# A change to a kernel

A Trainium2 kernel in raw Bass. Each change is traced through the code before it is run; then its result is given, and at the end why.

## The inputs

The reference program's inputs, by name, type and shape:

~~~text
x: float32 [3327, 512]
adj: int32 [3327, 3327]
L0_gnn_w_self: float32 [512, 512]
L0_gnn_w_neigh: float32 [512, 512]
L1_gnn_W: float32 [512, 512]
L1_gnn_a: float32 [256, 1]
L2_gnn_W_lin: float32 [512, 512]
L2_gnn_attn_w: float32 [128]
L3_gnn_W_self: float32 [512, 512]
L3_gnn_b_self: float32 [512]
L3_gnn_W_nb: float32 [512, 512]
L3_gnn_b_nb: float32 [512]
L3_gnn_W_comb: float32 [1024, 512]
L3_gnn_b_comb: float32 [512]
~~~

## The kernel

This version passes the check below. Parts that the changes do not touch are left out, as marked.

~~~python
import concourse.bass as bass
from concourse import mybir
from contextlib import ExitStack
P = 128
N, D = 3327, 512
T = (N + P - 1) // P
NP = T * P
TAIL = N - (T - 1) * P
SPLIT = 120
K = D // P
HALF = NP // 2
CT = 4
CW = CT * P
# ... lines 14 to 27 left out
class Chain:
    def __init__(self, eng, sem, per_step=0, step=0):
        self.eng, self.sem, self.at, self.per, self.n = eng, sem, step * per_step, per_step, 0
# ... lines 31 to 36 left out
def warm(t):
    return t >= 2
def in_pairs(n, body):
    for t in range(n):
        body(t, t % 2)
# ... lines 42 to 49 left out
class Layer0Inputs:
    def __init__(self, nc, ctx, x, adj, w):
        def sb(name, shape, dt=F32):
            return ctx.enter_context(nc.sbuf_tensor("l0_" + name, shape, dt, side="right"))
        def sem(name):
            return ctx.enter_context(nc.semaphore("l0_" + name))
        self.x, self.adj, self.w = x, adj, w
        self.rows = [sb(f"rows{i}", [P, HALF], I32) for i in range(2)]
# ... lines 58 to 62 left out
        self.xin = [sb(f"xin{i}", [P, D]) for i in range(2)]
        self.consts_in, self.x0_in = sem("consts_in"), sem("x0_in")
        self.folds_stored = sem("folds_stored")
        self.rows_in = [sem(f"rows_in{i}") for i in range(2)]
        self.x_in = [sem(f"x_in{i}") for i in range(2)]
# ... lines 68 to 76 left out
def weights_block(nc, w, scr, ident, ones, first, done_with):
    with ExitStack() as ctx:
        def sb(name, shape, dt=F32):
            return ctx.enter_context(nc.sbuf_tensor("w_" + name, shape, dt))
        def sem(name):
            done_with.append(nc.alloc_semaphore("w_" + name))
            return done_with[-1]
        folded = ["L3_gnn_W_self", "L3_gnn_W_nb"]
        turned = ["L0_gnn_w_self", "L2_gnn_W_lin"]
# ... lines 86 to 90 left out
        fold = [sb(f"fold{i}", [P, K, D]) for i in range(2)]
# ... lines 92 to 94 left out
        bias = sb("bias", [P, D])
# ... lines 96 to 109 left out
        block = ctx.enter_context(nc.Block())
        @block.sync
        def _(sp):
            def rows(ap):
# ... lines 114 to 134 left out
        def _(act):
            tail = (T - 1) * P
            x0_in = w["x"][0:tail, 0:1].rearrange("(t p) a -> p (t a)", p=P)
            with nc.allow_non_contiguous_dma("the first column of x, a row of it to a partition"):
                act.dma_start(x0col[:, 0:T - 1], x0_in).then_inc(x0col_in, 16)
                act.wait_ge(x0col_zero, 1)
                for lo, hi in ((0, SPLIT), (SPLIT, TAIL)):
                    act.dma_start(x0col[lo:hi, T - 1:T], w["x"][tail + lo:tail + hi, 0:1]).then_inc(x0col_in, 16)
            for c in range(NCH):
                w0 = chunk_tiles(c) * P
                act.wait_ge(x0_done, c + 1)
                nc.scalar.copy(first.x0row[:, c * CW:c * CW + w0], px0[c % 2][:, 0:w0]).then_inc(first.x0_in, 1)
        @block.gpsimd
        def _(pool):
            pc = Chain(pool, pool_chain)
            pc(nc.gpsimd.memset(ident[:], 0.0))
            pc(nc.gpsimd.affine_select(out=ident[:], in_=ident[:], compare_op=ALU.not_equal, fill=1.0,
                                       base=0, pattern=[[-1, P]], channel_multiplier=1))
            nc.gpsimd.memset(ones[:], 1.0).then_inc(consts, 1)
            pool.wait_ge(bcol_in, 2 * 16)
            for i in range(2):
                last = nc.gpsimd.tensor_copy(bwide[:, i * K:(i + 1) * K, :],
                                             bcol[:, i, :].unsqueeze(2).to_broadcast([P, K, P]))
            last.then_inc(wide_ready, 1)
        @block.tensor
        def _(pe):
# ... lines 161 to 212 left out
        def _(dve):
# ... lines 214 to 232 left out
def layer0_block(nc, x, adj, first, scr, ident, adjT, h, scores, degree, hmean, ones):
    H, d = 4, 128
    with ExitStack() as ctx:
        def sb(name, shape, dt=F32):
            return ctx.enter_context(nc.sbuf_tensor("l0_" + name, shape, dt))
        def pb(name, shape, dt=F32):
            return ctx.enter_context(nc.psum_tensor("l0_" + name, shape, dt))
        def sem(name):
            return ctx.enter_context(nc.semaphore("l0_" + name))
        rows, x0row, w0, w1, avec, nrow, xin = (
            first.rows, first.x0row, first.w0, first.w1, first.avec, first.nrow, first.xin)
        consts_in, x0_in, rows_in, x_in = first.consts_in, first.x0_in, first.rows_in, first.x_in
        rows_bf = [sb(f"rows_bf{i}", [P, HALF], BF16) for i in range(2)]
        identb = sb("identb", [P, P], BF16)
        xT = sb("xT", [P, K, P])
# ... lines 248 to 261 left out
        p_x, p_y, p_x1, p_h = pb("px", [P, D]), pb("py", [P, D]), pb("px1", [P, D]), pb("ph", [P, D])
# ... lines 263 to 267 left out
        px_done, xT_ready, y_done = sem("px_done"), sem("xT_ready"), sem("y_done")
# ... lines 269 to 276 left out
        x_t = x[0:(T - 1) * P, :].rearrange("(t p) c -> t p c", p=P)
        x1_t = scr["x1"].rearrange("(t p) c -> t p c", p=P)
        tail = (T - 1) * P
        block = ctx.enter_context(nc.Block())
        @block.sync
        def _(sp):
            def body(t, b):
# ... lines 284 to 311 left out
        def _(pool):
# ... lines 313 to 335 left out
            def body(j, b):
                if exists(j + 1):
                    degrees(j + 1, 1 - b)
                if exists(j - 1):
                    late(j - 1, 1 - b)
# ... lines 341 to 344 left out
        def _(pe):
# ... lines 346 to 385 left out
            def body(j, b):
                if exists(j + 1):
                    columns(j + 1, 0)
                if exists(j):
                    project0(j)
                if exists(j - 1):
                    transpose1(j - 1, 1 - b)
                if exists(j + 1):
                    columns(j + 1, 1)
                    transpose0(j + 1, 1 - b)
                if exists(j - 1):
                    project1(j - 1)
# ... lines 398 to 401 left out
        def _(act):
# ... lines 403 to 440 left out
            def body(j, b):
# ... lines 442 to 463 left out
        def _(dve):
# ... lines 465 to 526 left out
            def body(j, b):
                if exists(j + 2):
                    sums(j + 2, b, 0)
                if exists(j - 2):
                    head_scores(j - 2)
                if exists(j):
                    norm(j, b)
                if exists(j + 2):
                    sums(j + 2, b, 1)
                if exists(j):
                    scale(j, b)
                if j == T - 3:
                    nc.vector.memset(xin[1][96:P, :], 0.0).then_inc(last_pad, 1)
            skewed(body)
            head_scores(T - 1)
class Attention:
    def __init__(self, nc, ctx, tag, H, x_old, x_new, rho_rows, ident, h, scores, extra, mean):
        self.nc, self.ctx, self.tag, self.H, self.d = nc, ctx, tag, H, D // H
        self.ident, self.h, self.scores, self.extra, self.mean = ident, h, scores, extra, mean
        self.rho_rows = rho_rows
        self.x_in_t = x_old.rearrange("(t p) c -> t p c", p=P)
        self.x_out_t = x_new.rearrange("(t p) c -> t p c", p=P)
        self.parts = [(i, min(P, H * T - i)) for i in range(0, H * T, P)]
        sb, sem = self.sb, self.sem
        self.Bj, self.qj, self.rho = sb("Bj", [P, T, H]), sb("qj", [P, T, H]), sb("rho", [P, H, T])
        self.smax, self.smax_all = sb("smax", [P, H]), sb("smax_all", [P, H])
        self.rden = sb("rden", [P, CT, H])
        self.xin = [sb(f"xin{i}", [P, D]) for i in range(2)]
# ... lines 555 to 564 left out
        self.x_in = [sem(f"x_in{i}") for i in range(2)]
        self.x_out = [sem(f"x_out{i}") for i in range(2)]
# ... lines 567 to 570 left out
    def sb(self, name, shape, dt=F32):
        return self.ctx.enter_context(self.nc.sbuf_tensor(self.tag + name, shape, dt))
    def sem(self, name):
        return self.ctx.enter_context(self.nc.semaphore(self.tag + name))
    def vector_factors(self, dve):
        nc, H, scores = self.nc, self.H, self.scores
# ... lines 577 to 606 left out
    def scalar_exps(self, act):
        nc, H, scores = self.nc, self.H, self.scores
# ... lines 609 to 631 left out
        nc, H, d = self.nc, self.H, self.d
# ... lines 633 to 641 left out
        nc, H, d, z, e, rl = self.nc, self.H, self.d, self.z, self.e, self.rl
# ... lines 643 to 696 left out
class Projection2:
    STORED = AT1[-2]
    def __init__(self, nc, ctx, layer1, free_bank, attn_w, w2t, ident, h, scores):
        self.nc, self.layer1, self.ident, self.h, self.scores = nc, layer1, ident, h, scores
        self.H, self.d, self.attn_w, self.w2t, self.x_t = 8, 64, attn_w, w2t, layer1.x_out_t
        def sb(name, shape):
            return ctx.enter_context(nc.sbuf_tensor("p2_" + name, shape, F32))
        def pb(name):
            return ctx.enter_context(nc.psum_tensor("p2_" + name, [P, D], F32))
        def sem(name):
            return ctx.enter_context(nc.semaphore("p2_" + name))
        self.w2, self.avec, self.prod = sb("w2", [P, K, D]), sb("avec", [P, 2 * self.d]), sb("prod", [P, 2 * D])
        self.xin = [sb(f"xin{i}", [P, D]) for i in range(2)]
        self.xT = [sb(f"xT{i}", [P, K, P]) for i in range(2)]
        self.p_x, self.p_h = [free_bank, pb("px1")], [pb("ph0"), pb("ph1")]
        self.consts_in, self.px_done, self.xT_ready, self.h_done, self.h_ready, self.prod_ready, self.score_done = (
            sem(n) for n in ("consts_in", "px_done", "xT_ready", "h_done", "h_ready", "prod_ready", "score_done"))
        self.x_in = [sem(f"x_in{i}") for i in range(2)]
# ... lines 715 to 731 left out
    def tensor(self, pe):
        nc, p_x, p_h, xin, xT = self.nc, self.p_x, self.p_h, self.xin, self.xT
        pe.wait_ge(self.consts_in, 32)
        def transposes(t, b):
            pe.wait_ge(self.x_in[b], 8 * (t - b) + 16)
            if warm(t):
                pe.wait_ge(self.xT_ready, t - 1)
            for k in range(K):
                last = nc.tensor.transpose(p_x[b][:, k * P:(k + 1) * P], xin[b][:, k * P:(k + 1) * P], self.ident[:])
            last.then_inc(self.px_done, 1)
        def project(t, b):
            pe.wait_ge(self.xT_ready, t + 1)
# ... lines 744 to 748 left out
        def body(t, b):
            transposes(t, b)
            if not (t == 0):
                project(t - 1, 1 - b)
        in_pairs(T, body)
        project(T - 1, 1)
    def vector(self, dve):
        nc, H, d, h, prod = self.nc, self.H, self.d, self.h, self.prod
# ... lines 757 to 771 left out
        def body(t, b):
            dve.wait_ge(self.px_done, t + 1)
            if warm(t):
                dve.wait_ge(self.h_done, t - 1)
            nc.vector.tensor_copy(self.xT[b][:].rearrange("p k c -> p (k c)"), self.p_x[b][:]).then_inc(self.xT_ready, 1)
            if warm(t):
                head_scores(t - 2)
            if not (t == 0):
                copy_h(t - 1, 1 - b)
        dve.wait_ge(self.consts_in, 32)
# ... lines 782 to 785 left out
def attention1_block(nc, scr, ident, adjT, h, h_next, scores, empty, hmean, attn_w):
    H, d = 4, 128
    W = 4
    banks = [(0, 3), (3, 1)]
    with ExitStack() as ctx:
        A = Attention(nc, ctx, "a1_", H, scr["x1"], scr["x2"], scr["rho"], ident, h, scores, empty, hmean)
        wgt = [A.sb(f"wgt{i}", [P, CW]) for i in range(W)]
        rho_b = [A.sb(f"rho_b{i}", [P, CW]) for i in range(2)]
        att = [A.sb(f"att{i}", [P, CT, H, d + 1]) for i in range(2)]
        acc = [[ctx.enter_context(nc.psum_tensor(f"a1_acc{s}_{k}", [P, D], F32)) for k in range(2)]
# ... lines 796 to 798 left out
        w_ready, w_free, att_ready = A.sem("w_ready"), A.sem("w_free"), A.sem("att_ready")
        P2 = Projection2(nc, ctx, A, p_rho, attn_w, scr["w2t"], ident, h_next, scores)
        block = ctx.enter_context(nc.Block())
        @block.sync
        def _(sp):
            A.sync_rho(sp)
            def chunk(c):
                w = SIZE1[c]
                for head in range(H):
                    if c > 0 or head >= 2:
                        sp.wait_ge(w_ready, T * (H * c + head - 1))
# ... lines 810 to 819 left out
        def _(dve):
# ... lines 821 to 824 left out
            for c in range(NCH):
                w, i0 = SIZE1[c] * P, AT1[c] * P
                for head in range(H):
                    dve.wait_ge(rho_in[head % 2], 32 * c + 16 * (head // 2) + 16)
                    for j in range(T):
                        n = T * (H * c + head) + j
                        dve.wait_ge(w_free, n + 1)
                        nc.vector.scalar_tensor_tensor(
                            out=wgt[n % W][:, 0:w], in0=rho_b[head % 2][:, 0:w], scalar=A.qj[:, j, head:head + 1],
                            in1=adjT[:, j, i0:i0 + w], op0=ALU.max, op1=ALU.mult).then_inc(w_ready, 1)
# ... lines 835 to 837 left out
        def _(pe):
            A.tensor_rho(pe, p_rho)
            for c in range(NCH):
                for head in range(H):
                    bank = acc[head % 2]
                    for j in range(T):
# ... lines 844 to 850 left out
                        pe.wait_ge(w_ready, n + 1)
                        for m, (i0, cnt) in enumerate(banks):
                            for i in range(i0, min(i0 + cnt, SIZE1[c])):
                                last = nc.tensor.matmul(
                                    bank[m][:, (i - i0) * (d + 1):(i - i0 + 1) * (d + 1)],
# ... lines 856 to 860 left out
        def _(pool):
            A.pool_top(pool)
            for c in range(NCH):
                pool.wait_ge(att_ready, H * c + H)
                A.pool_denominators(pool, att[c % 2], c, AT1[c], SIZE1[c])
                for i in range(SIZE1[c]):
                    A.pool_tile(pool, att[c % 2], AT1[c] + i, i)
        @block.scalar
        def _(act):
            A.scalar_exps(act)
            A.scalar_scale(act)
            for c in range(NCH):
                for head in range(H):
                    act.wait_ge(w_free, W + T * (H * c + head + 1))
                    for m, (i0, cnt) in enumerate(banks):
                        cnt = min(i0 + cnt, SIZE1[c]) - i0
                        if cnt > 0:
                            last = nc.scalar.copy(att[c % 2][:, i0:i0 + cnt, head, :],
                                                  acc[head % 2][m][:, 0:cnt * (d + 1)].rearrange("p (n c) -> p n c", c=d + 1))
                    last.then_inc(att_ready, 1)
                    if c > 0 and head < SIZE1[c - 1]:
                        A.scalar_tile(act, AT1[c - 1] + head)
            for i in range(SIZE1[NCH - 1]):
# ... lines 884 to 890 stand in the diff
            return ctx.enter_context(nc.sbuf_tensor("f2_" + name, shape, F32))
        def sem(name):
# ... lines 893 to 899 stand in the diff
                             "rho_stored", "chain"))
    def vector(self, dve, bank):
        nc, H, scores = self.nc, self.H, self.scores
        sj, si = scores[:, :, H:2 * H], scores[:, :, 0:H]
        nc.vector.reduce_max(self.smax[:], sj.rearrange("p t h -> p h t"), AX.X).then_inc(self.smax_ready, 1)
        dve.wait_ge(self.smax_all_ready, 1)
        top = self.smax_all[:].unsqueeze(1).to_broadcast([P, T, H])
        nc.vector.tensor_tensor(si, si, top, ALU.add).then_inc(self.chain, 1)
# ... lines 908 to 911 left out
        for i, (r0, n) in enumerate(self.parts):
            dve.wait_ge(self.rhoT_done, len(self.parts))
            nc.vector.tensor_copy(self.rows[0:n, i * P:(i + 1) * P],
                                  bank[0:n, i * P:(i + 1) * P]).then_inc(self.rhoT_out, 1)
        dve.wait_ge(self.exps_ready, 3)
    def tensor(self, pe, bank):
        pe.wait_ge(self.exps_ready, 1)
        flat = self.rho[:].rearrange("p h t -> p (h t)")
        for i, (r0, n) in enumerate(self.parts):
            self.nc.tensor.transpose(bank[0:n, i * P:(i + 1) * P], flat[:, r0:r0 + n],
                                     self.ident[:]).then_inc(self.rhoT_done, 1)
        pe.wait_ge(self.rhoT_out, len(self.parts))
    def sync(self, sp):
        sp.wait_ge(self.rhoT_out, len(self.parts))
        for i, (r0, n) in enumerate(self.parts):
            sp.dma_start(self.rho_rows[r0:r0 + n, :], self.rows[0:n, i * P:(i + 1) * P]).then_inc(self.rho_stored, 16)
        sp.wait_ge(self.rho_stored, 16 * len(self.parts))
    def scalar(self, act):
        nc, H, scores = self.nc, self.H, self.scores
        act.wait_ge(self.args_ready, 2)
        nc.scalar.activation(self.rho[:].rearrange("p h t -> p t h"), scores[:, :, 0:H], ACT.Exp).then_inc(self.exps_ready, 1)
        nc.scalar.activation(self.Bj[:], scores[:, :, H:2 * H], ACT.Exp).then_inc(self.exps_ready, 1)
        nc.scalar.activation(self.qj[:], scores[:, :, H:2 * H], ACT.Exp, scale=SLOPE - 1.0).then_inc(self.exps_ready, 1)
    def pool(self, pool):
# ... lines 936 to 942 stand in the diff
    G = 4
    C = HT * 32
    W = 4
    U = 2 * H
    with ExitStack() as ctx:
        def sb(name, shape, dt=F32):
# ... lines 949 to 969 stand in the diff
         normed_ready, normed_out) = (
            sem(n) for n in ("const_ready", "hB0_ready", "hB_ready", "w_ready", "w_used", "acc_read",
                             "turned_ready", "turned_read", "link", "normed_ready", "normed_out"))
        (r_ready, var_ready, rstd_ready, tile_done, act_link) = (
# ... lines 974 to 986 stand in the diff
            F.sync(sp)
            by_head = scr["rho"].rearrange("(h t) p -> h (t p)", h=H)
            for u in range(U):
                half, head = u // H, u % H
                if u >= 2:
                    sp.wait_ge(w_ready, T * (u - 1))
                sp.dma_start(rho_b[u % 2][:], by_head[head, half * FD:(half + 1) * FD].partition_broadcast(P)
                             ).then_inc(rho_in[u % 2], 16)
                for k in first_half_tiles(u):
                    if k == 0:
                        sp.wait_ge(normed_out, 16 * H)
                    if k >= 2:
# ... lines 999 to 1014 stand in the diff
            nc.vector.memset(mhalf[:], -0.5)
            nc.vector.memset(epsc[:], EPS).then_inc(const_ready, 1)
            F.vector(dve, bank)
            nc.vector.tensor_tensor(h[:, :, 0, :], h[:, :, 0, :], F.Bj[:, :, 0:1].to_broadcast([P, T, d + 1]),
                                    ALU.mult).then_inc(hB0_ready, 1)
            def turn(u, k):
                if k == 0:
                    dve.wait_ge(w_used, T * (u + 1))
                    if u >= 1:
                        dve.wait_ge(turned_read, u)
                ins = nc.vector.transpose(turned[:, k, :, :].rearrange("p t c -> p (t c)"), acc[u % 2][k][:])
                ins.then_inc(acc_read, 1)
                if k == 2:
                    half = u // H
                    dve.wait_ge(acc_read, 3 * u + 3)
                    nc.vector.tensor_tensor(rden[:], turned[:, 2, :, 0], padrow[:, half * HT:(half + 1) * HT],
                                            ALU.add).then_inc(link, 1)
                    dve.wait_ge(link, u + 1)
                    nc.vector.reciprocal(rden[:], rden[:]).then_inc(turned_ready, 1)
            for u in range(U):
                half, head = u // H, u % H
                dve.wait_ge(rho_in[u % 2], 16 * (u // 2) + 16)
                for j in range(T):
                    n = T * u + j
                    if n >= W:
                        dve.wait_ge(w_used, n - W + 1)
                    nc.vector.scalar_tensor_tensor(
                        out=wgt[:, n % W, :], in0=rho_b[u % 2][:], scalar=F.qj[:, j, head:head + 1],
                        in1=adjT[:, j, half * FD:(half + 1) * FD], op0=ALU.max, op1=ALU.mult).then_inc(w_ready, 1)
# ... lines 1044 to 1055 stand in the diff
                nc.vector.tensor_tensor(row.rearrange("p (h d) -> p h d", d=d), h[:, k, :, 0:d], h[:, HT + k, :, 0:d],
                                        ALU.add).then_inc(tail_link, 1)
                dve.wait_ge(tail_link, 3 * k + 1)
                nc.vector.bn_stats(st[:, k, :], row).then_inc(tail_link, 1)
                dve.wait_ge(tail_link, 3 * k + 2)
                nc.vector.bn_aggr(mv[:, k, :], st[:, k, :]).then_inc(tail_link, 1)
# ... lines 1062 to 1067 stand in the diff
            for u in range(U):
                head = u % H
                for j in range(T):
                    n = T * u + j
                    if j == 0:
# ... lines 1073 to 1076 left out
                        if u >= 2:
                            pe.wait_ge(acc_read, 3 * (u - 1))
                    pe.wait_ge(w_ready, n + 1)
                    streams = wgt[:, n % W, :].rearrange("p (t c) -> p t c", c=P)
                    weights = [h[:, j, head, 0:32], h[:, j, head, 32:64], h[:, j, head, d:d + 1].to_broadcast([P, 32])]
                    for k in range(3):
                        for g in range(G):
                            last = nc.tensor.matmul(
                                acc[u % 2][k][32 * g:32 * g + 32, :].rearrange("p (t c) -> p t c", c=32),
# ... lines 1086 to 1091 stand in the diff
            pool.wait_ge(const_ready, 1)
# ... lines 1093 to 1101 stand in the diff
            act.wait_ge(F.exps_ready, 3)
            act.wait_ge(const_ready, 1)
            for head in range(1, H):
                for j in range(T):
                    last = nc.scalar.activation(h[:, j, head, :], h[:, j, head, :], ACT.Copy,
                                                scale=F.Bj[:, j, head:head + 1])
                last.then_inc(hB_ready, 1)
            def normalise(u):
# ... lines 1110 to 1113 left out
                for t in range(HT):
                    out = normed[:, t, :] if half == 0 else h[:, t, head, 0:d]
                    last = nc.scalar.activation(out.rearrange("p (k c) -> p k c", c=32), turned[:, 0:2, t, :], ACT.Copy,
                                                scale=rden[:, t:t + 1])
                    if u == U - 1:
                        last.then_inc(tail_normed, 1)
                if u < U - 1:
                    last.then_inc(turned_read, 1)
                if half == 0:
                    act.wait_ge(turned_read, u + 1)
                    act.dma_start(att_p[:, 0:HT, head * d:(head + 1) * d], normed[:]).then_inc(normed_out, 16)
            def norm(k):
                x = xx[k % 2]
                act.wait_ge(r_ready, k + 1)
                nc.scalar.activation(xa[k % 2][:], x[:], ACT.Copy, accum_out=sm[:]).then_inc(act_link, 1)
# ... lines 1129 to 1131 left out
                nc.scalar.activation(xa[k % 2][:], x[:], ACT.Square, bias=nm[:], accum_out=ss[:]).then_inc(act_link, 1)
                act.wait_ge(act_link, 4 * k + 3)
                nc.scalar.activation(var[:], ss[:], ACT.Identity, bias=epsc[:], scale=1.0 / D).then_inc(var_ready, 1)
                act.wait_ge(rstd_ready, k + 1)
                nc.scalar.activation(shift[:], nm[:], ACT.Identity, scale=rstd[:]).then_inc(act_link, 1)
                act.wait_ge(act_link, 4 * k + 4)
# ... lines 1138 to 1148 stand in the diff
                                     scale=rstd_b[:, k:k + 1]).then_inc(act_link, 1)
# ... lines 1150 to 1257 stand in the diff
                def project_y(t, b):
                    if t == 0:
                        pe.wait_ge(w_nb_in, 16)
                    pe.wait_ge(xT_in[b], 8 * (t - b) + 16)
                    if warm(t):
                        pe.wait_ge(lo_ready, t - 1)
                    for k in range(K):
                        last = nc.tensor.matmul(p_y[b][:], xT2[b][:, k, :], w_nb[:, k, :],
                                                start=(k == 0), stop=(k == K - 1))
                    last.then_inc(ymm_done, 1)
# ... lines 1268 to 1276 stand in the diff
                in_pairs(T, high)
            @block.vector
            def _(dve):
                def low(t, b):
                    dve.wait_ge(hi_ready, t + 1)
                    nc.vector.tensor_tensor(parts[:, t, 1, :], p_y[b][:], parts[:, t, 0, :].bitcast(F32),
                                            ALU.subtract).then_inc(lo_ready, 1)
                in_pairs(T, low)
        def sb(name, shape, dt=F32):
            return ctx.enter_context(nc.sbuf_tensor("l3_" + name, shape, dt))
        C = 4
        cols = [sb(f"cols{i}", [P, CW], F32R) for i in range(C)]
        xin = [sb(f"xres{i}", [P, D]) for i in range(2)]
# ... lines 1290 to 1294 left out
        acc = [[ctx.enter_context(nc.psum_tensor(f"l3_acc{s}_{i}", [P, D], F32)) for i in range(CT)]
               for s in range(2)]
        cols_ready, cols_free, sum_done, chain, acc_read, var_ready, rstd_ready, o_ready, chain0, res_ready = (
            sem("cols_ready"), sem("cols_free"), sem("sum_done"), sem("chain"), sem("acc_read"),
# ... lines 1299 to 1304 left out
        block = ctx.enter_context(nc.Block())
        @block.sync
        def _(sp):
            def load(t, b):
                if warm(t):
                    sp.wait_ge(o_out[b], 8 * (t - b))
                sp.dma_start(xin[b][:], x_t[t]).then_inc(in_[b], 16)
                sp.dma_start(zin[b][:], z_t[t]).then_inc(in_[b], 16)
            def store(t, b):
                sp.wait_ge(o_ready, t + 1)
                if t == T - 1:
                    for lo, hi in ((0, SPLIT), (SPLIT, TAIL)):
                        sp.dma_start(out[tail + lo:tail + hi, :], zin[b][lo:hi, :]).then_inc(o_out[b], 16)
                else:
                    sp.dma_start(out_t[t], zin[b][:]).then_inc(o_out[b], 16)
            def body(t, b):
                if warm(t):
                    store(t - 2, b)
                load(t, b)
# ... lines 1324 to 1329 left out
        def _(act):
            act.sem_inc(cols_free, C)
            def group(g, gb):
                w = chunk_tiles(g) * P
                def convert(j, b):
                    b = (b + T * gb) % C
                    act.wait_ge(cols_free, T * g + j + 1)
                    nc.scalar.copy(cols[b][:, 0:w],
                                   adjT[:, bass.ds(j, 1), bass.ds(CW * g, w)].rearrange("p a c -> p (a c)")
                                   ).then_inc(cols_ready, 1)
                in_fours(T, convert)
            in_pairs(NCH, group)
        @block.tensor
        def _(pe):
            def group(g, gb):
                def step(j, b):
                    b = (b + T * gb) % C
                    first, end = j == 0, j == T - 1
                    if first and warm(g):
                        pe.wait_ge(acc_read, CT * (g - 1))
# ... lines 1350 to 1357 left out
                pe.wait_ge(cols_free, T * g + T + C)
# ... lines 1359 to 1361 left out
        def _(pool):
            nc.gpsimd.memset(mhalf[:], -0.5).then_inc(const_ready, 1)
            pool.wait_ge(const_ready, 1)
            def root(t, b):
                pool.wait_ge(var_ready, t + 1)
                nc.gpsimd.tensor_tensor(rstd[:], ve[:], mhalf[:], ALU.pow).then_inc(rstd_ready, 1)
            in_pairs(T, root)
        @block.vector
        def _(dve):
# ... lines 1371 to 1377 left out
            def tile(t, b, sums):
                link = Chain(dve, chain, 2, t)
                dve.wait_ge(in_[b], 16 * (t - b) + 32)
                nc.vector.scalar_tensor_tensor(out=zin[b][:], in0=sums[:], scalar=rdeg[:, bass.ds(t, 1)], in1=zin[b][:],
                                               op0=ALU.mult, op1=ALU.add).then_inc(acc_read, 1)
                dve.wait_ge(acc_read, t + 1)
                nc.vector.scalar_tensor_tensor(out=xin[b][:], in0=zin[b][:], scalar=0.0, in1=xin[b][:],
                                               op0=ALU.max, op1=ALU.add).then_inc(res_ready, 1)
# ... lines 1386 to 1389 left out
                nc.vector.tensor_scalar(ve[:], mv[:, 1:2], EPS, None, ALU.add).then_inc(var_ready, 1)
# ... lines 1391 to 1395 left out
            in_pairs(NCH, group)
def build(nc, w, out):
    x, adj = w["x"], w["adj"]
    def dram(name, shape):
        return nc.dram_tensor(name, shape, F32, kind="Internal").ap()
    scr = {"w2t": dram("w2t", [P, K, D]), "fold": dram("fold", [2, P, K, D]),
           "bias": dram("bias_all", [P, D]),
           "x1": dram("x1", [NP, D]), "x2": dram("x2", [NP, D]),
           "x3": dram("x3", [NP, D]), "att": dram("att", [NP, D]), "z": dram("z", [NP, D]), "x3T": dram("x3T", [T, P, K, P]),
           "rho": dram("rho", [8 * T, P])}
    with ExitStack() as ctx:
        def sb(name, shape, dt=F32):
            return ctx.enter_context(nc.sbuf_tensor(name, shape, dt))
        ident = sb("ident", [P, P])
        ones = sb("ones", [P, P])
        inputs0 = ExitStack()
# ... lines 1412 to 1414 left out
        weights_block(nc, w, scr, ident, ones, first, done_with)
        degree = sb("degree", [P, T])
        padrow = sb("padrow", [P, T])
        empty = sb("empty", [P, T])
        adjT = sb("adjT", [P, T, NP], U8)
        with ExitStack() as c2:
            hbuf = c2.enter_context(nc.sbuf_tensor("hbuf", [P, T * (D + 8)], F32))
# ... lines 1422 to 1435 stand in the diff
        @block.vector
        def _(dve):
            nc.vector.tensor_scalar(empty[:], degree[:], 0.0, None, ALU.is_equal)
            nc.vector.memset(padrow[:], 0.0).then_inc(zeroed, 1)
            dve.wait_ge(zeroed, 1)
            nc.vector.tensor_copy(padrow[:, T - 1:T], ident[:, P - 1:P])
_INS = ['x', 'adj', 'L0_gnn_w_self', 'L0_gnn_w_neigh', 'L1_gnn_W', 'L1_gnn_a', 'L2_gnn_W_lin', 'L2_gnn_attn_w',
        'L3_gnn_W_self', 'L3_gnn_b_self', 'L3_gnn_W_nb', 'L3_gnn_b_nb', 'L3_gnn_W_comb', 'L3_gnn_b_comb']
def kernel(**inputs):
# ... lines 1445 to 1450 left out
    for name in _INS:
        a = _np.ascontiguousarray(inputs[name])
        arrays[f"in_{name}_dram"] = a
        aps[name] = nc.dram_tensor(f"in_{name}_dram", a.shape, _mybir.dt.from_np(a.dtype), kind="ExternalInput").ap()
# ... lines 1455 to 1458 left out
~~~

## The check

Each version is built for the chip and then run in the instruction-level simulator with its race detector on. The run must end, and the outputs must be finite and agree with the reference within bounds. A version can fail by a data race, a semaphore race, a deadlock, NaN or inf, wrong values, a read of memory that it has not written, or a refusal by the build. The simulator fills memory that was never written with NaN and refuses most reads of bytes that still belong to an earlier tile.

## Change 1, to the kernel above

~~~diff
--- before.py
+++ after.py
@@ -884,7 +884,7 @@
                 A.scalar_tile(act, AT1[NCH - 1] + i)
             A.stored(act)
 class Factors2:
-    def __init__(self, nc, ctx, H, ident, scores, rho_rows):
+    def __init__(self, nc, ctx, H, ident, scores, rho_rows, rows):
         self.nc, self.H, self.ident, self.scores, self.rho_rows = nc, H, ident, scores, rho_rows
         self.parts = [(i, min(P, H * T - i)) for i in range(0, H * T, P)]
         def sb(name, shape):
@@ -893,7 +893,7 @@
             return ctx.enter_context(nc.semaphore("f2_" + name))
         self.Bj, self.qj, self.rho = sb("Bj", [P, T, H]), sb("qj", [P, T, H]), sb("rho", [P, H, T])
         self.smax, self.smax_all = sb("smax", [P, H]), sb("smax_all", [P, H])
-        self.rows = sb("rows", [P, len(self.parts) * P])
+        self.rows = rows
         (self.smax_ready, self.smax_all_ready, self.args_ready, self.exps_ready, self.rhoT_done, self.rhoT_out,
          self.rho_stored, self.chain) = (
             sem(n) for n in ("smax_ready", "smax_all_ready", "args_ready", "exps_ready", "rhoT_done", "rhoT_out",
@@ -936,7 +936,7 @@
         pool.wait_ge(self.smax_ready, 1)
         self.nc.gpsimd.partition_all_reduce(self.smax_all[:], self.smax[:], P,
                                             bass.bass_isa.ReduceOp.max).then_inc(self.smax_all_ready, 1)
-def attention2_block(nc, scr, ident, adjT, h, scores, padrow):
+def attention2_block(nc, scr, ident, adjT, h, scores, padrow, w_nb, w_nb_in):
     H, d = 8, 64
     HT = T // 2
     FD = HT * P
@@ -949,21 +949,28 @@
             return ctx.enter_context(nc.sbuf_tensor("a2_" + name, shape, dt))
         def sem(name):
             return ctx.enter_context(nc.semaphore("a2_" + name))
-        F = Factors2(nc, ctx, H, ident, scores, scr["rho"])
+        turned = sb("turned", [P, 3, HT, 32])
+        F = Factors2(nc, ctx, H, ident, scores, scr["rho"], turned[:].rearrange("p k t c -> p (k t c)"))
         wgt = sb("wgt", [P, W, FD])
         rho_b = [sb(f"rho_b{i}", [P, FD]) for i in range(2)]
-        turned = sb("turned", [P, 3, HT, 32])
         normed = sb("normed", [P, HT, d])
         rden = sb("rden", [P, HT])
-        xa, xx = [sb(f"xa{i}", [P, D]) for i in range(2)], [sb(f"xx{i}", [P, D]) for i in range(2)]
+        w_self = sb("w_self", [P, K, D])
+        xa, xx = [w_self[:, i, :] for i in range(2)], [w_self[:, 2 + i, :] for i in range(2)]
         mhalf, epsc = sb("mhalf", [P, 1]), sb("epsc", [P, 1])
         sm, nm, ss, var, rstd, shift = (sb(n, [P, 1]) for n in ("sm", "nm", "ss", "var", "rstd", "shift"))
         st, mv = sb("st", [P, HT, 6]), sb("mv", [P, HT, 2])
         nm_b, var_b, rstd_b, shift_b = (sb(n, [P, HT]) for n in ("nm_b", "var_b", "rstd_b", "shift_b"))
         xr = wgt[:].rearrange("p w c -> p (w c)").rearrange("p (t c) -> p t c", c=D)
-        acc = [[ctx.enter_context(nc.psum_tensor(f"a2_acc{s}_{k}", [P, C], F32)) for k in range(3)]
-               for s in range(2)]
-        bank = ctx.enter_context(nc.psum_tensor("a2_p_rho", [P, D], F32))
+        acc_banks = [[ctx.enter_context(nc.psum_tensor(f"a2_acc{s}_{k}", [P, D], F32)) for k in range(3)]
+                     for s in range(2)]
+        acc = [[acc_banks[s][k][:, 0:C] for k in range(3)] for s in range(2)]
+        p_z = [ctx.enter_context(nc.psum_tensor(f"a2_pz{i}", [P, D], F32)) for i in range(2)]
+        bank, p_x = p_z[0], acc_banks[0][0:2]
+        bias = normed[:].rearrange("p t c -> p (t c)")[:, 0:D]
+        xin = [rho_b[0][:, i * D:(i + 1) * D] for i in range(2)]
+        xT = [rho_b[1][:, i * D:(i + 1) * D].rearrange("p (k c) -> p k c", c=P) for i in range(2)]
+        zt = [rho_b[i][:, 2 * D:3 * D] for i in range(2)]
         rho_in = [sem(f"rho_in{i}") for i in range(2)]
         ln_in, ln_out = [sem(f"ln_in{i}") for i in range(2)], [sem(f"ln_out{i}") for i in range(2)]
         (const_ready, hB0_ready, hB_ready, w_ready, w_used, acc_read, turned_ready, turned_read, link,
@@ -974,13 +981,17 @@
             sem(n) for n in ("r_ready", "var_ready", "rstd_ready", "tile_done", "act_link"))
         (tail_normed, x_in, tail_link, tail_var, tail_rstd, tail_done, x_out) = (
             sem(n) for n in ("tail_normed", "x_in", "tail_link", "tail_var", "tail_rstd", "tail_done", "x_out"))
+        (consts_in, px_done, xT_ready, zmm_done, z_ready) = (
+            sem(n) for n in ("consts_in", "px_done", "xT_ready", "zmm_done", "z_ready"))
+        z_in, z_out, xT_out = ([sem(f"{n}{i}") for i in range(2)] for n in ("z_in", "z_out", "xT_out"))
+        z_t = scr["z"].rearrange("(t p) c -> t p c", p=P)
         x2_t = scr["x2"].rearrange("(t p) c -> t p c", p=P)
         x3_t = scr["x3"].rearrange("(t p) c -> t p c", p=P)
         x2_p = scr["x2"].rearrange("(t p) c -> p t c", p=P)
         att_t = scr["att"].rearrange("(t p) c -> t p c", p=P)
         att_p = scr["att"].rearrange("(t p) c -> p t c", p=P)
         def first_half_tiles(u):
-            return range(2 * (u - H - 1), min(2 * (u - H), HT)) if u > H else range(0)
+            return range(min(3 * (u - H - 1), HT), min(3 * (u - H), HT)) if u > H else range(0)
         block = ctx.enter_context(nc.Block())
         @block.sync
         def _(sp):
@@ -999,16 +1010,30 @@
                         sp.wait_ge(ln_out[k % 2], 16 * (k // 2))
                     sp.dma_start(xa[k % 2][:], att_t[k]).then_inc(ln_in[k % 2], 16)
                     sp.dma_start(xx[k % 2][:], x2_t[k]).then_inc(ln_in[k % 2], 16)
+                if u == U - 2:
+                    for b in range(2):
+                        sp.wait_ge(ln_out[b], 16 * ((HT + 1 - b) // 2))
+                    sp.dma_start(w_self[:], scr["fold"][0]).then_inc(consts_in, 16)
+                    sp.dma_start(bias, scr["bias"]).then_inc(consts_in, 16)
+                    sp.dma_start(w_nb[:], scr["fold"][1]).then_inc(w_nb_in, 16)
                 if u >= H + 2:
+                    sp.wait_ge(w_used, T * (u - 1))
                     sp.dma_start(h[:, HT:T, u - H - 2, 0:d], x2_p[:, HT:T, (u - H - 2) * d:(u - H - 1) * d]).then_inc(x_in, 16)
+            sp.wait_ge(w_ready, T * (U - 1))
+            for t in range(2):
+                sp.dma_start(xin[t], x3_t[t]).then_inc(z_in[t], 16)
             for head in (H - 2, H - 1):
                 sp.wait_ge(w_used, T * (H + head + 1))
                 sp.dma_start(h[:, HT:T, head, 0:d], x2_p[:, HT:T, head * d:(head + 1) * d]).then_inc(x_in, 16)
-            for k in range(HT):
-                sp.wait_ge(tail_done, k + 1)
-                sp.dma_start(x3_t[HT + k], xr[:, k, :]).then_inc(x_out, 16)
+            for t in range(2, T + 2):
+                if t < HT:
+                    sp.wait_ge(px_done, t - 1)
+                    sp.dma_start(xin[t % 2], x3_t[t]).then_inc(z_in[t % 2], 16)
+                sp.wait_ge(xT_ready, t - 1)
+                sp.dma_start(scr["x3T"][t - 2], xT[t % 2]).then_inc(xT_out[t % 2], 16)
             for b in range(2):
-                sp.wait_ge(ln_out[b], 16 * ((HT + 1 - b) // 2))
+                sp.wait_ge(xT_out[b], 16 * (T // 2))
+                sp.wait_ge(z_out[b], 16 * (T // 2))
             sp.wait_ge(x_out, 16 * HT)
         @block.vector
         def _(dve):
@@ -1044,12 +1069,19 @@
                     if u >= 1 and j in (4, 6, 8):
                         turn(u - 1, (j - 4) // 2)
                     for k in first_half_tiles(u):
-                        if j == 12 + 6 * (k % 2):
+                        if j == 11 + 5 * (k % 3):
                             dve.wait_ge(ln_in[k % 2], 32 * (k // 2) + 32)
                             nc.vector.tensor_tensor(xx[k % 2][:], xx[k % 2][:], xa[k % 2][:], ALU.add).then_inc(r_ready, 1)
             for k in range(3):
                 turn(U - 1, k)
             dve.wait_ge(x_in, 16 * H)
+            def add_bias(t):
+                if t == 0:
+                    dve.wait_ge(consts_in, 32)
+                dve.wait_ge(zmm_done, t + 1)
+                if t >= 2:
+                    dve.wait_ge(z_out[t % 2], 16 * (t // 2))
+                nc.vector.tensor_tensor(zt[t % 2], p_z[t % 2][:], bias, ALU.add).then_inc(z_ready, 1)
             for k in range(HT):
                 dve.wait_ge(tail_normed, k + 1)
                 row = xr[:, k, :]
@@ -1062,6 +1094,10 @@
                 dve.wait_ge(tail_link, 3 * k + 3)
                 nc.vector.tensor_scalar(var_b[:, k:k + 1], mv[:, k, 1:2], EPS, None, ALU.add)
                 nc.vector.tensor_scalar(nm_b[:, k:k + 1], mv[:, k, 0:1], -1.0, None, ALU.mult).then_inc(tail_var, 1)
+                if k % 2 == 1:
+                    add_bias(k // 2)
+            for t in range(HT // 2, T):
+                add_bias(t)
         @block.tensor
         def _(pe):
             F.tensor(pe, bank)
@@ -1086,6 +1122,33 @@
                                 weights[k], streams[:, :, 32 * g:32 * g + 32],
                                 start=(j == 0), stop=(j == T - 1), skip_group_check=True)
                     last.then_inc(w_used, 1)
+            def transposes(t):
+                if t < HT:
+                    pe.wait_ge(z_in[t % 2], 16 * (t // 2) + 16)
+                else:
+                    pe.wait_ge(tail_done, t - HT + 1)
+                if t >= 2:
+                    pe.wait_ge(xT_ready, t - 1)
+                row = xin[t % 2] if t < HT else xr[:, t - HT, :]
+                for k in range(K):
+                    last = nc.tensor.transpose(p_x[t % 2][:, k * P:(k + 1) * P], row[:, k * P:(k + 1) * P], ident[:])
+                last.then_inc(px_done, 1)
+            def project_z(t):
+                if t == 0:
+                    pe.wait_ge(consts_in, 32)
+                pe.wait_ge(xT_ready, t + 1)
+                if t >= 2:
+                    pe.wait_ge(z_ready, t - 1)
+                for k in range(K):
+                    last = nc.tensor.matmul(p_z[t % 2][:], xT[t % 2][:, k, :], w_self[:, k, :],
+                                            start=(k == 0), stop=(k == K - 1))
+                last.then_inc(zmm_done, 1)
+            pe.wait_ge(acc_read, 3 * (U - 1))
+            transposes(0)
+            for t in range(1, T):
+                transposes(t)
+                project_z(t - 1)
+            project_z(T - 1)
         @block.gpsimd
         def _(pool):
             F.pool(pool)
@@ -1093,9 +1156,16 @@
             for k in range(HT):
                 pool.wait_ge(var_ready, k + 1)
                 nc.gpsimd.tensor_tensor(rstd[:], var[:], mhalf[:], ALU.pow).then_inc(rstd_ready, 1)
+            def store_z(t):
+                pool.wait_ge(z_ready, t + 1)
+                pool.dma_start(z_t[t], zt[t % 2]).then_inc(z_out[t % 2], 16)
             for k in range(HT):
                 pool.wait_ge(tail_var, k + 1)
                 nc.gpsimd.tensor_tensor(rstd_b[:, k:k + 1], var_b[:, k:k + 1], mhalf[:], ALU.pow).then_inc(tail_rstd, 1)
+                if k % 2 == 1:
+                    store_z(k // 2)
+            for t in range(HT // 2, T):
+                store_z(t)
         @block.scalar
         def _(act):
             F.scalar(act)
@@ -1138,11 +1208,19 @@
                 nc.scalar.activation(x[:], x[:], ACT.Identity, bias=shift[:], scale=rstd[:]).then_inc(tile_done, 1)
                 act.wait_ge(tile_done, k + 1)
                 act.dma_start(x3_t[k], x[:]).then_inc(ln_out[k % 2], 16)
+            def turned_x(t):
+                act.wait_ge(px_done, t + 1)
+                if t >= 2:
+                    act.wait_ge(zmm_done, t - 1)
+                    act.wait_ge(xT_out[t % 2], 16 * (t // 2))
+                nc.scalar.copy(xT[t % 2].rearrange("p k c -> p (k c)"), p_x[t % 2][:]).then_inc(xT_ready, 1)
             for u in range(U):
+                if u == U - 1:
+                    turned_x(0)
+                    turned_x(1)
                 normalise(u)
                 for k in first_half_tiles(u + 1):
                     norm(k)
-            act.wait_ge(tile_done, HT)
             for k in range(HT):
                 act.wait_ge(tail_rstd, k + 1)
                 nc.scalar.activation(shift_b[:, k:k + 1], nm_b[:, k:k + 1], ACT.Identity,
@@ -1150,108 +1228,30 @@
                 act.wait_ge(act_link, 4 * HT + k + 1)
                 nc.scalar.activation(xr[:, k, :], xr[:, k, :], ACT.Identity, bias=shift_b[:, k:k + 1],
                                      scale=rstd_b[:, k:k + 1]).then_inc(tail_done, 1)
-def layer3_block(nc, out, scr, ident, adjT, degree):
+                act.wait_ge(tail_done, k + 1)
+                act.dma_start(x3_t[HT + k], xr[:, k, :]).then_inc(x_out, 16)
+                if k % 2 == 1:
+                    turned_x(2 + k // 2)
+            for t in range(2 + HT // 2, T):
+                turned_x(t)
+def layer3_block(nc, out, scr, ident, adjT, degree, c2, w_nb, w_nb_in):
     with ExitStack() as ctx:
         def sem(name):
             return ctx.enter_context(nc.semaphore("l3_" + name))
         x_t = scr["x3"].rearrange("(t p) c -> t p c", p=P)
         z_t = scr["z"].rearrange("(t p) c -> t p c", p=P)
-        consts_in, w_nb_in, px_done, xT_ready, zmm_done, z_ready, ymm_done, hi_ready, lo_ready = (
-            sem("consts_in"), sem("w_nb_in"), sem("px_done"), sem("xT_ready"), sem("zmm_done"),
-            sem("z_ready"), sem("ymm_done"), sem("hi_ready"), sem("lo_ready"))
-        x_in, z_out, xT_out, xT_in = ([sem(f"{n}{i}") for i in range(2)]
-                                      for n in ("x_in", "z_out", "xT_out", "xT_in"))
-        c2 = ExitStack()
-        w_nb = c2.enter_context(nc.sbuf_tensor("l3_w_nb", [P, K, D], F32, side="right"))
+        ymm_done, hi_ready, lo_ready = sem("ymm_done"), sem("hi_ready"), sem("lo_ready")
+        xT_in = [sem(f"xT_in{i}") for i in range(2)]
         xT2 = [c2.enter_context(nc.sbuf_tensor(f"l3_xT2_{i}", [P, K, P], F32, side="right")) for i in range(2)]
-        with ExitStack() as c1:
-            def sb1(name, shape):
-                return c1.enter_context(nc.sbuf_tensor("l3_" + name, shape, F32))
-            def pb1(name):
-                return [c1.enter_context(nc.psum_tensor(f"l3_{name}{i}", [P, D], F32)) for i in range(2)]
-            xin, zt = [sb1(f"xin{i}", [P, D]) for i in range(2)], [sb1(f"zt{i}", [P, D]) for i in range(2)]
-            xT = [sb1(f"xT{i}", [P, K, P]) for i in range(2)]
-            bias, w_self = sb1("bias", [P, D]), sb1("w_self", [P, K, D])
-            p_x, p_z = pb1("px"), pb1("pz")
-            block = c1.enter_context(nc.Block())
-            @block.sync
-            def _(sp):
-                sp.dma_start(w_self[:], scr["fold"][0]).then_inc(consts_in, 16)
-                sp.dma_start(bias[:], scr["bias"]).then_inc(consts_in, 16)
-                def load_x(t, b):
-                    if warm(t):
-                        sp.wait_ge(px_done, t - 1)
-                    sp.dma_start(xin[b][:], x_t[t]).then_inc(x_in[b], 16)
-                    if t == 1:
-                        sp.dma_start(w_nb[:], scr["fold"][1]).then_inc(w_nb_in, 16)
-                    if warm(t):
-                        store_xT(t - 2, b)
-                def store_xT(t, b):
-                    sp.wait_ge(xT_ready, t + 1)
-                    sp.dma_start(scr["x3T"][t], xT[b][:]).then_inc(xT_out[b], 16)
-                in_pairs(T, load_x)
-                store_xT(T - 2, 0)
-                store_xT(T - 1, 1)
-                for t in range(2):
-                    sp.wait_ge(xT_out[t], 16)
-                    sp.dma_start(xT2[t][:], scr["x3T"][t]).then_inc(xT_in[t], 16)
-            @block.gpsimd
-            def _(pool):
-                def store(t, b):
-                    pool.wait_ge(z_ready, t + 1)
-                    pool.dma_start(z_t[t], zt[b][:]).then_inc(z_out[b], 16)
-                in_pairs(T, store)
-            @block.tensor
-            def _(pe):
-                def transposes(t, b):
-                    pe.wait_ge(x_in[b], 8 * (t - b) + 16)
-                    if warm(t):
-                        pe.wait_ge(xT_ready, t - 1)
-                    for k in range(K):
-                        last = nc.tensor.transpose(p_x[b][:, k * P:(k + 1) * P], xin[b][:, k * P:(k + 1) * P], ident[:])
-                    last.then_inc(px_done, 1)
-                def project_z(t, b):
-                    if t == 0:
-                        pe.wait_ge(consts_in, 32)
-                    pe.wait_ge(xT_ready, t + 1)
-                    if not (t < 2):
-                        pe.wait_ge(z_ready, t - 1)
-                    for k in range(K):
-                        last = nc.tensor.matmul(p_z[b][:], xT[b][:, k, :], w_self[:, k, :],
-                                                start=(k == 0), stop=(k == K - 1))
-                    last.then_inc(zmm_done, 1)
-                def body(t, b):
-                    transposes(t, b)
-                    if not (t == 0):
-                        project_z(t - 1, 1 - b)
-                in_pairs(T, body)
-                project_z(T - 1, 1)
-            @block.scalar
-            def _(act):
-                def turned(t, b):
-                    act.wait_ge(px_done, t + 1)
-                    if warm(t):
-                        act.wait_ge(zmm_done, t - 1)
-                        act.wait_ge(xT_out[b], 8 * (t - b))
-                    nc.scalar.copy(xT[b][:].rearrange("p k c -> p (k c)"), p_x[b][:]).then_inc(xT_ready, 1)
-                in_pairs(T, turned)
-            @block.vector
-            def _(dve):
-                dve.wait_ge(consts_in, 32)
-                def add_bias(t, b):
-                    dve.wait_ge(zmm_done, t + 1)
-                    if warm(t):
-                        dve.wait_ge(z_out[b], 8 * (t - b))
-                    nc.vector.tensor_tensor(zt[b][:], p_z[b][:], bias[:], ALU.add).then_inc(z_ready, 1)
-                in_pairs(T, add_bias)
         parts = ctx.enter_context(nc.sbuf_tensor("l3_parts", [P, T, 2, D], F32R))
         with c2:
             p_y = [c2.enter_context(nc.psum_tensor(f"l3_py{i}", [P, D], F32)) for i in range(2)]
             block = c2.enter_context(nc.Block())
             @block.sync
             def _(sp):
-                for t in range(2, T):
-                    sp.wait_ge(ymm_done, t - 1)
+                for t in range(T):
+                    if t >= 2:
+                        sp.wait_ge(ymm_done, t - 1)
                     sp.dma_start(xT2[t % 2][:], scr["x3T"][t]).then_inc(xT_in[t % 2], 16)
             @block.tensor
             def _(pe):
@@ -1268,9 +1268,6 @@
                 in_pairs(T, project_y)
             @block.scalar
             def _(act):
-                for b in range(2):
-                    act.wait_ge(z_out[b], 16 * (T // 2))
-                    act.wait_ge(xT_out[b], 16 * (T // 2))
                 def high(t, b):
                     act.wait_ge(ymm_done, t + 1)
                     nc.scalar.copy(parts[:, t, 0, :], p_y[b][:]).then_inc(hi_ready, 1)
@@ -1422,14 +1419,19 @@
             scores = c2.enter_context(nc.sbuf_tensor("scores", [P, T, 16], F32))
             h1 = hbuf[:, 0:T * (D + 4)].rearrange("p (t h d) -> p t h d", t=T, h=4)
             h2 = hbuf[:].rearrange("p (t h d) -> p t h d", t=T, h=8)
-            hmean = c2.enter_context(nc.sbuf_tensor("hmean", [P, D], F32))
+            c4 = ExitStack()
+            hmean = c4.enter_context(nc.sbuf_tensor("hmean", [P, D], F32))
             layer0_block(nc, x, adj, first, scr, ident, adjT, h1, scores, degree, hmean, ones)
             inputs0.close()
             nc.clear_and_free_semaphores(done_with)
             pad_block(nc, zeroed, padrow, empty, degree, ident)
             attention1_block(nc, scr, ident, adjT, h1, h2, scores, empty, hmean, w["L2_gnn_attn_w"])
-            attention2_block(nc, scr, ident, adjT, h2, scores, padrow)
-        layer3_block(nc, out, scr, ident, adjT, degree)
+            c4.close()
+            c3 = ExitStack()
+            w_nb = c3.enter_context(nc.sbuf_tensor("l3_w_nb", [P, K, D], F32, side="right"))
+            w_nb_in = c3.enter_context(nc.semaphore("l3_w_nb_in"))
+            attention2_block(nc, scr, ident, adjT, h2, scores, padrow, w_nb, w_nb_in)
+        layer3_block(nc, out, scr, ident, adjT, degree, c3, w_nb, w_nb_in)
 def pad_block(nc, zeroed, padrow, empty, degree, ident):
     with ExitStack() as ctx:
         block = ctx.enter_context(nc.Block())
~~~

### Trace

1. Hunks in order.
 - `Factors2`: `rows` becomes a passed view.
 - `attention2_block` signature: gains `w_nb`, `w_nb_in`.
 - Buffers: `turned` also backs `rows`; `xa`/`xx` lie in the new `w_self`; `bias` lies in `normed`; `xin`, `xT`, `zt` lie in `rho_b`. Six `acc_banks` and two `p_z` banks; `bank` is `p_z[0]`; `p_x` is `acc_banks[0][0:2]`.
 - Semaphores: `consts_in`, `px_done`, `xT_ready`, `zmm_done`, `z_ready`, `z_in`, `z_out`, `xT_out`. `first_half_tiles` goes from two to three tiles a unit.
 - SP: constant loads at `u == U - 2`, a `w_used` wait, x3 loads, x3T stores.
 - DVE: new j slots, `add_bias`. PE: `transposes`, `project_z`. Pool: `store_z`. Act: `turned_x`, the x3 tail store, one wait dropped.
 - `layer3_block`: the z phase is removed; `xT2` loads start at t = 0.
 - `build`: `hmean` in `c4`, `w_nb` in `c3`.

2. Sizes. T = 26, HT = 13, U = 16, FD = 1664. `rows` needs 256 columns and `turned` has 1248. `bias` needs 512 and `normed` has 832. `xin` and `xT` take columns 0:1024 of their `rho_b`, and `zt` takes 1024:1536, below 1664. `xr` is 13*512 = 6656 = 4*1664. PSUM has 6 + 2 = 8 full banks, exactly the chip's eight; 416 columns of `acc` fit in 512.

3. SBUF bytes per partition, printed tensors. `ident` and `ones` 1024, three [P,T] 312, `adjT` 86528, `hbuf` 54080, `scores` 1664: 143608. Attention2: `turned` 4992, Bj/qj/rho 2496, smax pair 64, `wgt` 26624, `rho_b` 13312, `normed` 3328, `rden` 52, `w_self` 8192, eight scalars 32, `st`/`mv` 416, four [P,HT] 208: 59716. With `w_nb` 8192 the total is 211516. The Trainium skill's SBUF page gives about 208 KiB usable, so about 1,300 bytes remain. Rounding each small tensor up to 32 bytes adds under 450. It fits, tightly; `c4.close()` returning 2048 is what makes room. Lines 1412-1414 are left out.

4. `rows` over `turned`. DVE writes `rows`, and SP stores them and waits `rho_stored`, 16*2, before any `rho_in` load. DVE first writes `turned` in `turn(0)` at u = 1, after `dve.wait_ge(rho_in[u % 2], ...)`. That wait orders it behind the stores.

5. Three tiles a unit. u = 9..13 give k = 0-2, 3-5, 6-8, 9-11, 12; u = 14 and 15 are empty. The slot `j == 11 + 5 * (k % 3)` gives j = 11, 16, 21, all below 26 and in k order. Can SP deadlock, since k = 11 needs tile 9 stored within the same unit? At u = 12 SP waits `ln_out[1]` at 80, covering k = 1, 3, 5, 7, 9. Tile 9 is added at j = 11; Act reaches `norm(9)` after `normalise(11)`, whose `turned_ready` comes at j = 8. Neither needs the j = 21 slot. For k = 2 at u = 9, tile 0 follows the same way. No cycle.

6. `w_self` over `xa`/`xx`. At u = 14 SP waits `ln_out[b]` at 16*7 and 16*6, all 13 tiles. Each store follows `tile_done`, hence the DVE add and the Act scratch writes. Tile 12 is added at u = 13, whose rho load was issued before this wait, so the wait is reachable. `bias` over `normed`: normed is written only for u < 8, and SP waited `normed_out` at 128 before k = 0. Both are ordered.

7. `xin` over `rho_b[0]`, last used by u = 14. `sp.wait_ge(w_ready, T * (U - 1))` = 390 means DVE finished u = 14. x3 rows 0 and 1 had landed by step 6. `xT` over `rho_b[1]`, used by u = 15: Act writes after `px_done` 1; PE's `transposes(0)` follows its u = 15 matmuls, which waited `w_ready` 416. `zt` is written by DVE after its own reads, with `zmm_done` closing the same chain.

8. PSUM reuse. `p_x` are banks of `acc[0]`, last filled at u = 14. `pe.wait_ge(acc_read, 3 * (U - 1))` = 45 requires `turn(14)` complete. `turn(15)` reads `acc[1]`, other banks. `p_z[0]` was the rho bank; PE waited `rhoT_out` in `F.tensor`. PE writes and Act reads of one `p_x` bank are separated by `px_done` and `xT_ready`; `p_z` by `zmm_done` and `z_ready`. No shared-bank overlap.

9. Pipeline start. Act, after `normalise(14)`, runs `turned_x(0)`, `turned_x(1)`, then `normalise(15)`. Does that hold up `turn(15)`? It needs `turned_read` 15, from `normalise(14)`, already issued. PE runs `transposes(0)`, `transposes(1)`, `project_z(0)`, needing only the first two loads and `xT_ready` 1. SP waits `w_used` 416 before loading x3[2], but all matmuls precede `transposes(0)` in the PE stream. Closed.

10. Middle trip. `turned_x(m)` sits at Act k = 2m-3, `add_bias(b)` at DVE k = 2b+1, `store_z(b)` at Pool k = 2b+1. For b = 3 at k = 7: `zmm_done` 4 needs `xT_ready` 4, which is `turned_x(3)` at Act k = 3, needing `tail_rstd` 4, long given. `z_out[1]` 16 is `store_z(1)` at Pool k = 3. `turned_x(5)` at Act k = 7 needs `zmm_done` 4, `px_done` 6, and `xT_out[1]` 32, which SP issues at t = 5 after `xT_ready` 4. Every dependency points to an earlier k; `tail_var` is incremented before `add_bias` in the same k.

11. End. Act's remaining turns are t = 8..25, DVE and Pool t = 6..25. `transposes(13)` waits `tail_done` 1, and t = 25 waits 13; Act's k loop holds no turn past `turned_x(7)`, so 13 arrives. SP's loop ends at t = 27, storing x3T[25] after `xT_ready` 26. Final waits `xT_out` and `z_out` 208 each match 13 DMAs per parity, and `x_out` 208 matches Act's 13. Each new parity semaphore (`z_in`, `z_out`, `xT_out`) has one DMA in flight, so the skill's warning about DMAs sharing a semaphore does not bite there; `consts_in`, `x_in` and `x_out` are waited at full totals.

12. The tail. `xr` in `wgt` is written by DVE after `w_used` 416 and read by PE and the store after `tail_done`; those are two reads. The dropped `tile_done` wait is covered by the one inside each `norm`. The x_in loads gain `w_used` T*(u-1), so head u-10 is finished at PE (unit u-2).

13. Layer 3. The removed waits on `z_out` and `xT_out` are now SP's at the end of attention2, ahead of the block end. `xT2` loads of t = 0 and 1 need no buffer wait; later ones wait `ymm_done` t-1. PE still waits `w_nb_in` 16, whose only increment is the u = 14 load. `c3` holds `w_nb` and its semaphore until `with c2` ends, after the inner block. `hmean` has no use after attention1. The stores of `scr["fold"]` and `scr["bias"]` are left out; the reads move from layer 3 to attention2, still after layer 0, where `done_with` is cleared.

14. Operands: transposes and matmuls write PSUM from SBUF; Act copies PSUM to SBUF; `add_bias` takes one PSUM and one SBUF input; Pool touches only SBUF and DRAM. All legal.

15. No fault found. The riskiest new access is Act's write of `xT` over `rho_b[1]`, closed by `act.wait_ge(px_done, t + 1)` behind PE's last `w_ready` wait. The residual risks are the tight SBUF total and the unseen weight stores. The forecast is a pass.

Verdict before the run: it passes the check (chance of passing: 87 in 100).

### Result

The version passed the check. It also gave the right result on a Trainium2 chip.

## Why change 1 passed

A near version failed with a data race:

~~~text
RaceCondition: Single-core race (core 0)
WRITE(hbuf) without proper synchronization with prior op READ(hbuf) which is PE instruction #8463, but this WRITE is only synchronized with PE instructions through #8459. The current op is SDMA packets on HWDGE queue of SP (qSPDynamicHW) engines 0,1,2,3,4,5,6,7,8,9,10,11,12,13,14,15 (#206 on engine 0).
Prior Instruction I-17098 :  PE Matmult out=[dt.float32@a2_acc1_0_set+49152:[[512, 32], [1, 416]]] in=[dt.float32@a2_wgt_set+96:[[6656, 128], [128, 13], [1, 32]], dt.float32@hbuf_set+11765:[[13520, 128], [1, 32]]] start_tensor_calc=False stop_tensor_calc=False tile_size=(128, 32) tile_position=(0, 96) 
[cut]
~~~

From that version to this one:

~~~diff
--- before.py
+++ after.py
@@ -1018,4 +1018,5 @@
                     sp.dma_start(w_nb[:], scr["fold"][1]).then_inc(w_nb_in, 16)
                 if u >= H + 2:
+                    sp.wait_ge(w_used, T * (u - 1))
                     sp.dma_start(h[:, HT:T, u - H - 2, 0:d], x2_p[:, HT:T, (u - H - 2) * d:(u - H - 1) * d]).then_inc(x_in, 16)
             sp.wait_ge(w_ready, T * (U - 1))
~~~

The easiest break is SP's x2 load into `h[:, HT:T, u - H - 2, 0:d]`, which overwrites the matmul weights of head u-10. Their last reader is PE unit u-2, whose final matmul raises `w_used` to T*(u-1). `sp.wait_ge(w_used, T * (u - 1))` waits for exactly that. The Trainium skill says matmuls complete in program order, so the increment on `last` covers the unit.

The message fits u = 15. Offset 11765 = 22*520 + 5*65 is j 22, head 5; units 5 and 13 both read that into `a2_acc1_0`, and the counts below leave only unit 13 uncovered, n = 360. Without the line SP held only `w_ready` 364. DVE's last step, n = 363, had waited `w_used` 360, which proves PE through n = 359. With 12 matmuls a step, #8459 ends n = 359, and #8463 is the k = 0, g = 3 matmul of n = 360.

The kernel before the change had no such line. There, u = 15 still loaded tile 12 after an `ln_out` wait on tile 10, which DVE added in unit 14 after `turn(13)` had waited `w_used` 364. Three tiles a unit leave u = 15 empty, so that cover goes. The deciding rule, that `w_ready` proves a `wgt` row written and not consumed, comes from the code; the message confirms it. The near version on a chip: not run.

The trace in hindsight. The forecast was right. Step 12 decided it: "head u-10 is finished at PE (unit u-2)" names the guard and the correct unit. It did not show that the new tile schedule had taken away the older cover, and step 15 ranked the `xT` overlay as riskier.

Step 9 is false in "needing only the first two loads and `xT_ready` 1": `project_z(0)` also waits `consts_in` 32, and `transposes(0)` follows a wait on `acc_read` 45. Both arrive, so its conclusion stands. Step 10 is too wide in "Every dependency points to an earlier k": `store_z(b)` at Pool k = 2b+1 waits `z_ready` b+1, which `add_bias(b)` raises at the same k. No cycle follows, because `tail_rstd` for that k is raised before `store_z(b)` and `add_bias(b)` itself waits only on earlier k.

The byte total 211516 recounts. Steps 3 and 13 left open the unprinted allocations and the `fold` and `bias` stores; the pass in simulator and on chip settles both for this build.

To carry over. When a change moves loads to other trips of a loop, recheck every buffer overwrite in the emptied trips: a wait that the moved loads carried may have been the only proof that PE had finished reading, and a producer's semaphore shows that its data was written, not that this data was consumed.
